# A change to a kernel

A Trainium2 kernel in raw Bass. Each change is traced through the code before it is run; then its result is given, and at the end why.

## The inputs

The reference program's inputs, by name, type and shape:

~~~text
x: float32 [4, 512, 512]
ctx_2048: float32 [4, 64, 512]
mask_BxS2_ik0: int32 [4, 64]
L0_xattn_Wq: float32 [512, 512]
L0_xattn_bq: float32 [512]
L0_xattn_Wk: float32 [512, 512]
L0_xattn_bk: float32 [512]
L0_xattn_Wv: float32 [512, 512]
L0_xattn_bv: float32 [512]
L0_xattn_Wo: float32 [512, 512]
L0_xattn_bo: float32 [512]
L0_xattn_ln_gamma: float32 [512]
L0_xattn_ln_beta: float32 [512]
L0_xattn_residual_scale: float32 []
L0_ffn_router_w: float32 [8, 512]
L0_ffn_down_w: float32 [8, 16, 512]
L0_ffn_up_w: float32 [8, 512, 16]
~~~

## The kernel

This version passes the check below. Parts that the changes do not touch are left out, as marked.

~~~python
from contextlib import ExitStack
import numpy as np
import concourse.bass as bass
from concourse import mybir
ALU = mybir.AluOpType
ACT = mybir.ActivationFunctionType
AX = mybir.AxisListType
F32 = mybir.dt.float32
F32R = mybir.dt.float32r
I32 = mybir.dt.int32
U8 = mybir.dt.uint8
P = 128
NH = 16
E = 8
EPS = 1e-5
RES_SCALE_MAX = 0.3
CLIP = 50.0
LIM = 10000.0
FLT_MAX = float(np.finfo(np.float32).max)
# ... lines 20 to 69 stand in the diff
    HD = H // NH
    EI = up_t.shape[0]
    EXP_I = EI // E
    KC = H // P
    NT = S // P
    NP = NH // 2
    VW = 2 * HD + 2
    FW = EI + E
    SCALE = 1.0 / float(np.sqrt(HD))
    EXP_HI = float(np.exp(np.float64(CLIP)))
# ... lines 80 to 88 stand in the diff
        def sb(name, shape, dt=F32):
            return stack.enter_context(nc.sbuf_tensor(name, shape, dt))
        def sem(name):
            return stack.enter_context(nc.semaphore(name))
        def split(name, shape):
# ... lines 94 to 105 stand in the diff
        dr_flat = dr_raw[:, :, :].rearrange("p k n -> p (k n)")
        vbd = dr_flat[:, 0:NP * VW].rearrange("p (n w) -> p n w", n=NP)
        ctx_words = KC * B * T // 4
        ctx_notnan, ctx_finite = (
            dr_flat[:, i * ctx_words:(i + 1) * ctx_words].bitcast(U8).rearrange("p (k n) -> p k n", k=KC)
            for i in range(2))
        dr_hl = sb("dr_hl", [P, KC, 2, FW], F32R)
        dr_hi, dr_lo = dr_hl[:, :, 0, :], dr_hl[:, :, 1, :]
        up_raw = sb("up_raw", [EI, H])
        up_hi, up_lo = split("up", [EI, H])
        compare = sb("compare", [P, 4, NT * E * E])
        ctx_clean = compare[:, :, :]
        k_hl = sb("k_hl", [P, 2, KC, B * T], F32R)
        kbd = sb("kbd", [P, 2 * KC, 2, 2 * T], F32R)
        vbd_all = sb("vbd_all", [P, B, NP, VW])
        q_hi, q_lo = split("q", [P, KC, S])
# ... lines 122 to 130 left out
        ctx_lim = hidden[:, 0:KC * B * T].rearrange("p (k n) -> p k n", k=KC)
        hidt_hi, hidt_lo = split("hidt", [EI, NT, P])
        ident = sb("ident", [P, P])
        least = sb("least", [P, E, E])
        ones_k = sb("ones_k", [33, P], F32R)
        ones_f = sb("ones_f", [33, P])
        bo_raw = hid_out[0:33, :]
        bo_hl = sb("bo_hl", [33, H], F32R)
        bo_hi32 = hidt_hi[0:33, :, :].rearrange("p t n -> p (t n)")
        gamma_bc = sb("gamma_bc", [P, H])
        gamma_rs = gamma_bc
        beta_bc = sb("beta_bc", [P, H])
        bv_bc = sb("bv_bc", [P, H])
        bq_sb = sb("bq_sb", [P, KC])
        bk_sb = sb("bk_sb", [P, KC])
        rs_raw = sb("rs_raw", [P, 1])
        act_first = sb("act_first", [P, 1])
        rs_sb = sb("rs_sb", [P, 1])
        rs_sq = sb("rs_sq", [P, 1])
        mask_sb = sb("mask_sb", [P, B], I32)
# ... lines 151 to 154 left out
        minus_half = sb("minus_half", [P, B * NT])
# ... lines 156 to 175 left out
        diff, beats = (compare[:, i, :].rearrange("p (t e f) -> p t e f", t=NT, e=E) for i in range(2))
        rank = sb("rank", [P, NT, E])
        kept = sb("kept", [P, NT, E])
        lsum = sb("lsum", [P, NT])
        lrec = sb("lrec", [P, NT])
        gate = sb("gate", [P, NT, E])
# ... lines 182 to 190 stand in the diff
        zeroed, ident_ok, half_ok, least_ok, ones_ok = (
            sem("zeroed"), sem("ident_ok"), sem("half_ok"), sem("least_ok"), sem("ones_ok"))
        bo_step, rs_step, mask_step, vones_ok = (
            sem("bo_step"), sem("rs_step"), sem("mask_step"), sem("vones_ok"))
        ctx_part, ctx_ok = sem("ctx_part"), sem("ctx_ok")
        wq_hi_ok, wq_lo_ok, wo_hi_ok, wo_lo_ok, ffn_hi_ok, ffn_lo_ok = [
            sem(n) for n in ("wq_hi_ok", "wq_lo_ok", "wo_hi_ok", "wo_lo_ok", "ffn_hi_ok", "ffn_lo_ok")]
        k_hi_ok, v_ok, kbd_ok, vbd_ok = sem("k_hi_ok"), sem("v_ok"), sem("kbd_ok"), sem("vbd_ok")
        ln_st_ok, ln_mv_ok, ln_ve_ok, ln_rstd_ok, hs_ok = (
            sem("ln_st_ok"), sem("ln_mv_ok"), sem("ln_ve_ok"), sem("ln_rstd_ok"), sem("hs_ok"))
        hst_hi_ok, q_hi_ok = sem("hst_hi_ok"), sem("q_hi_ok")
        exp_ok, probs_ok = sem("exp_ok"), sem("probs_ok")
        rz_ok = sem("rz_ok")
        attt_hi_ok = sem("attt_hi_ok")
        xb_ok = sem("xb_ok")
        d_st_ok, d_mv_ok, d_ve_ok, d_rstd_ok, x1_ok = (
            sem("d_st_ok"), sem("d_mv_ok"), sem("d_ve_ok"), sem("d_rstd_ok"), sem("x1_ok"))
        n_st_ok, n_mv_ok, n_ve_ok, n_rstd_ok, x1n_ok, x1t_hi_ok = (
            sem("n_st_ok"), sem("n_mv_ok"), sem("n_ve_ok"), sem("n_rstd_ok"), sem("x1n_ok"), sem("x1t_hi_ok"))
        tanh_ok, cross_ok, lmax_ok, lsub_ok, lexp_ok = (
            sem("tanh_ok"), sem("cross_ok"), sem("lmax_ok"), sem("lsub_ok"), sem("lexp_ok"))
        diff_ok, beats_ok, rank_ok, kept_ok, lsum_ok, lrec_ok, gate_ok, hid_ok, hidg_ok, hidt_hi_ok = [
            sem(n) for n in ("diff_ok", "beats_ok", "rank_ok", "kept_ok", "lsum_ok", "lrec_ok", "gate_ok",
                             "hid_ok", "hidg_ok", "hidt_hi_ok")]
        block = stack.enter_context(nc.Block())
        def wide(w):
# ... lines 217 to 251 stand in the diff
                n = len(pairs)
                for i, (w, m) in enumerate(pairs):
                    last = pe.matmul(dst, w, m, start=start and i == 0, stop=stop and i == n - 1)
                return last
            def three(hi_w, lo_w, hi_m, lo_m):
                return [(hi_w, hi_m), (hi_w, lo_m), (lo_w, hi_m)]
            def take(ring, part, use, free=mm_free):
                freed = ring.freed(part, use)
                if freed:
                    pe.wait_ge(exp_ok if freed[0] else free, freed[1])
                return ring.bank(part, use)
            def transposes(part, use, src):
                bank = ps_t[take(ring_t, part, use, t_free)]
                for c in range(len(src)):
                    mmi = pe.transpose(bank[:, c * P:(c + 1) * P], src[c], ident[:, :])
                mmi.then_inc(t_full, 1)
            def chunks(buffer, t):
                return [buffer[:, t, c * P:(c + 1) * P] for c in range(KC)]
            def hs_transpose(part, bb, t):
                pe.wait_ge(hs_ok, NT * bb + t + 1)
                transposes(part, f"h{t}", chunks(hs, t))
            def query(part, m):
                k = take(ring_r, part, CHUNK[m])
                if m == 0:
                    pe.wait_ge(t_free, ring_t.count(part, "h3"))
                pairs = []
                for c in range(KC):
# ... lines 279 to 291 stand in the diff
                c, i = p // 2, p % 2
                passes(ps_r[k][:, :],
                       three(kbd[:, c, i, :], kbd[:, KC + c, i, :], q_hi[:, c, :], q_lo[:, c, :])).then_inc(s_full, 1)
            def weigh(b, t, g):
                k = take(ring_v, b, f"v{t}{g}", v_free)
                if t == 0:
                    pe.wait_ge(probs_ok, NP * b + 4 * g + 4)
                for i in range(4):
                    p = 4 * g + i
                    mmi = pe.matmul(ps_v[k][:, i * VW:(i + 1) * VW], probs[:, p, t * P:(t + 1) * P],
                                    vbd[:, p, :], start=True, stop=True)
                mmi.then_inc(v_full, 1)
            def att_transpose(b, t):
                pe.wait_ge(v_free, ring_v.count(b, f"v{t}1"))
                transposes(b, f"c{t}", chunks(att, t))
            def project(b, t):
                pe.wait_ge(t_free, ring_t.count(b, f"c{t}"))
# ... lines 309 to 316 left out
            def down(part, j):
                for t in (2 * j, 2 * j + 1):
                    k = take(ring_v, part, f"f{t}", v_free)
                    pe.wait_ge(t_free, ring_t.count(part, f"n{t}"))
                    both, cross = ps_v[k][:, 0:2 * FW], ps_v[k][:, FW:2 * FW]
                    for c in range(KC):
                        last = c == KC - 1
                        if last:
                            pe.matmul(cross, x1t_lo[:, t, c, :], dr_hi[:, c, :], start=False, stop=False)
                        mmi = pe.matmul(both, x1t_hi[:, t, c, :], dr_hl[:, c, :, :].rearrange("p a n -> p (a n)"),
# ... lines 327 to 329 left out
                    mmi.then_inc(v_full, 1)
# ... lines 331 to 333 left out
            def up(part, t):
                if t % 2 == 0:
                    pe.wait_ge(t_free, ring_t.count(part, f"a{t // 2}"))
                k = take(ring_r, part, f"U{t}")
                passes(ps_r[k][:, :], three(hidt_hi[:, t, :], hidt_lo[:, t, :], up_hi[:, :], up_lo[:, :])
                       ).then_inc(mm_full, 1)
            def step(b, experts=True, ahead=True):
                pe.wait_ge(kbd_ok, 4 * (b + 1))
                scores(b, 0)
                scores(b, 1)
                if experts:
                    x1n_transpose(b, b - 1, 0)
                    x1n_transpose(b, b - 1, 1)
                scores(b, 2)
# ... lines 348 to 353 stand in the diff
                if experts:
                    down(b, 0)
                pe.wait_ge(mm_free, ring_r.count(b, "q3"))
# ... lines 357 to 364 left out
                if ahead:
                    hs_transpose(b, b + 1, 2)
                    hs_transpose(b, b + 1, 3)
                weigh(b, 1, 0)
                weigh(b, 1, 1)
                if experts:
                    x1n_transpose(b, b - 1, 2)
# ... lines 372 to 381 stand in the diff
                    hid_transpose(b, b - 1, 0)
                weigh(b, 3, 0)
# ... lines 384 to 393 left out
                elif experts:
# ... lines 395 to 397 left out
                project(b, 2)
                project(b, 3)
# ... lines 400 to 427 stand in the diff
            x1n_transpose(AFTER, B - 1, 1)
            down(AFTER, 0)
# ... lines 430 to 439 left out
        def _(act):
            def hi(part, use, dst, done):
                act.wait_ge(t_full, ring_t.count(part, use))
                c = dst.shape[1]
# ... lines 444 to 454 stand in the diff
                               bias=ln_bias[:, bass.ds(tile, 1)], scale=ln_rstd[:, bass.ds(tile, 1)]
                               ).then_inc(hs_ok, 1)
            def x1_norm(bb, t):
                act.wait_ge(n_rstd_ok, 2 * (NT * bb + t + 1))
                act.activation(x1n[:, t, :], xs[:, NT * bb + t, :], ACT.Identity, bias=n_bias[:, t:t + 1],
                               scale=n_rstd[:, t:t + 1]).then_inc(x1n_ok, 1)
            def query_hi(part, m):
                act.wait_ge(mm_full, ring_r.count(part, CHUNK[m]))
                act.activation(q_hi[:, m, :], ps_r[ring_r.bank(part, CHUNK[m])][:, :], ACT.Identity,
                               bias=bq_sb[:, m:m + 1]).then_inc(q_hi_ok, 1)
            def key_hi(m):
                act.wait_ge(mm_full, ring_r.count(BEFORE, f"K{m}"))
                act.activation(k_hl[:, 0, m, :], ps_r[ring_r.bank(BEFORE, f"K{m}")][:, 0:B * T], ACT.Identity,
                               bias=bk_sb[:, m:m + 1]).then_inc(k_hi_ok, 1)
# ... lines 469 to 472 left out
            def hs_hi(part, t):
                hi(part, f"h{t}", hst_hi[:, t, :, :], hst_hi_ok)
# ... lines 475 to 496 left out
            def step(b, experts=True, ahead=True):
                exp_scores(b, 0)
                exp_scores(b, 1)
                if experts:
                    x1_hi(b, 0)
# ... lines 502 to 509 stand in the diff
                exp_scores(b, 4)
# ... lines 511 to 513 left out
                if ahead:
# ... lines 515 to 521 stand in the diff
                    hs_norm(b + 1, 2)
                    hs_norm(b + 1, 3)
                    hs_hi(b, 2)
                    hs_hi(b, 3)
                if experts:
# ... lines 527 to 539 left out
                if experts:
# ... lines 541 to 543 left out
                att_hi(b, 2)
# ... lines 545 to 593 stand in the diff
            x1_hi(AFTER, 1)
# ... lines 595 to 605 left out
        def _(dve):
# ... lines 607 to 609 left out
            def ln_stats(tiles):
                for t in tiles:
                    dve.bn_stats(ln_st[:, t, :], xs[:, t, :]).then_inc(ln_st_ok, 1)
                for t in tiles:
                    dve.wait_ge(ln_st_ok, t + 1)
                    dve.bn_aggr(ln_mv[:, t, :], ln_st[:, t, :]).then_inc(ln_mv_ok, 1)
                some = slice(tiles[0], tiles[-1] + 1)
                dve.wait_ge(ln_mv_ok, tiles[-1] + 1)
                dve.tensor_scalar(ln_ve[:, some], ln_mv[:, some, 1], EPS, None, ALU.add).then_inc(ln_ve_ok, 1)
                dve.tensor_scalar(ln_nm[:, some], ln_mv[:, some, 0], -1.0, None, ALU.mult).then_inc(ln_ve_ok, 1)
            def lo(part, use, dst, hi_part, hi_ok, n):
# ... lines 621 to 623 left out
                dve.tensor_tensor(dst, src, hi_part.bitcast(F32), ALU.subtract).then_inc(t_free, 1)
            def hs_lo(part, bb, t):
                lo(part, f"h{t}", hst_lo[:, t, :, :], hst_hi[:, t, :, :], hst_hi_ok, NT * bb + t + 1)
# ... lines 627 to 633 left out
            def query_lo(part, bb, m):
                dve.wait_ge(q_hi_ok, KC * bb + m + 1)
                dve.scalar_tensor_tensor(q_lo[:, m, :], ps_r[ring_r.bank(part, CHUNK[m])][:, :], bq_sb[:, m:m + 1],
                                         q_hi[:, m, :].bitcast(F32), ALU.add, ALU.subtract).then_inc(mm_free, 1)
            def key_lo(m):
                dve.wait_ge(k_hi_ok, m + 1)
                dve.scalar_tensor_tensor(k_hl[:, 1, m, :], ps_r[ring_r.bank(BEFORE, f"K{m}")][:, 0:B * T],
# ... lines 641 to 648 stand in the diff
                        src = bank[rows_in, :].rearrange("p (n s d) -> p n s d", s=2, d=HD)[:, :, s, :]
                        bias = bv_bc[rows_in, :].rearrange("p (n s d) -> p n s d", s=2, d=HD)[:, :, s, :]
                        final = (i, s) == (1, 1)
                        if final:
                            dve.wait_ge(v_ok, 3 * (j + 1))
                        dve.tensor_tensor(vbd_all[rows_out, 2 * j + i, :, s * HD:(s + 1) * HD], src, bias, ALU.add
                                          ).then_inc(mm_free if final else v_ok, 1)
# ... lines 656 to 659 left out
            def normalise(b, halves):
                def values_of(half):
                    return ps_v[ring_v.bank(b, f"v{half}")][:, 0:4 * VW].rearrange("p (n w) -> p n w", n=4)
                def reciprocals(half):
                    t, g = int(half[0]), int(half[1])
                    dve.wait_ge(v_full, ring_v.count(b, f"v{half}"))
                    dve.reciprocal(rz[:, t, g, :, :], values_of(half)[:, :, 2 * HD:VW]).then_inc(rz_ok, 1)
                def product(half):
                    t, g = int(half[0]), int(half[1])
                    order = [u[1:] for u in V_STEP if u[0] == "v"]
# ... lines 670 to 680 left out
            def centre(b, tiles):
                bank = {t: ps_r[ring_r.bank(b, f"W{t}")] for t in tiles}
# ... lines 683 to 696 left out
            def residual(bb, tiles, centred):
                n = {t: NT * bb + t + 1 for t in tiles}
                x_tile = {t: xs[:, NT * bb + t, :] for t in tiles}
                dve.wait_ge(xb_ok, NT * bb + NT)
                for t in tiles:
                    dve.wait_ge(mm_free, centred[t])
                    dve.wait_ge(d_rstd_ok, n[t])
                    dve.scalar_tensor_tensor(x_tile[t], cen[:, t, :], d_rstd[:, t:t + 1], x_tile[t], ALU.mult, ALU.add
                                             ).then_inc(x1_ok, 1)
                for t in tiles:
                    hold(x1_ok, n[t])
                    dve.bn_stats(n_st[:, t, :], x_tile[t]).then_inc(n_st_ok, 1)
                for t in tiles:
                    hold(n_st_ok, n[t])
                    dve.bn_aggr(n_mv[:, t, :], n_st[:, t, :]).then_inc(n_mv_ok, 1)
                for t in tiles:
                    dve.wait_ge(n_mv_ok, n[t])
                    dve.tensor_scalar(n_nm[:, t:t + 1], n_mv[:, t, 0:1], -1.0, None, ALU.mult).then_inc(n_ve_ok, 1)
                    dve.tensor_scalar(n_ve[:, t:t + 1], n_mv[:, t, 1:2], EPS, None, ALU.add).then_inc(n_ve_ok, 1)
            def router(part, bb, j):
                n, ts = 2 * bb + j + 1, slice(2 * j, 2 * j + 2)
                for t in (2 * j, 2 * j + 1):
                    bank = ps_v[ring_v.bank(part, f"f{t}")]
# ... lines 720 to 728 left out
            def gating(part, bb, j):
# ... lines 730 to 753 left out
                dve.tensor_tensor(hidg[:, ts, :].rearrange("p t (e i) -> p t e i", e=E),
                                  hid[:, ts, :].rearrange("p t (e i) -> p t e i", e=E),
                                  gate[:, ts, :].unsqueeze(3).broadcast_to([P, 2, E, EXP_I]), ALU.mult
                                  ).then_inc(hidg_ok, 1)
            def finish(part, bb, t):
                dve.wait_ge(mm_full, ring_r.count(part, f"U{t}"))
# ... lines 760 to 766 stand in the diff
                if experts:
                    last_residual(b)
                query_lo(b, b, 2)
                if experts:
# ... lines 771 to 782 stand in the diff
                normalise(b, ["00", "01"])
                if ahead:
                    hs_lo(b, b + 1, 2)
                    hs_lo(b, b + 1, 3)
                normalise(b, ["10", "11"])
                if experts:
                    x1_lo(b, b - 1, 2)
                    x1_lo(b, b - 1, 3)
                if experts:
# ... lines 792 to 808 stand in the diff
                    gating(b, b - 1, 1)
# ... lines 810 to 822 left out
                else:
# ... lines 824 to 827 left out
                    residual(b, (0, 1), {t: ring_r.count(b, f"W{t}") for t in (0, 1)})
                    centre(b, (2,))
# ... lines 830 to 877 stand in the diff
            dve.tensor_copy(ones_k[:, :], ones_f[:, :]).then_inc(ones_ok, 1)
# ... lines 879 to 898 stand in the diff
            x1_lo(AFTER, B - 1, 1)
# ... lines 900 to 915 left out
        def _(pool):
# ... lines 917 to 923 left out
            def add_beta(bb):
                for t in range(NT):
                    xt = xs[:, NT * bb + t, :]
                    pool.tensor_tensor(xt, xt, beta_bc[:, :], ALU.add).then_inc(xb_ok, 1)
# ... lines 928 to 941 left out
            def rivals(part, bb, j):
# ... lines 943 to 945 left out
                pool.wait_ge(v_free, ring_v.count(part, f"f{2 * j + 1}"))
                pool.tensor_tensor(diff[:, ts, :, :], other, mine, ALU.subtract).then_inc(diff_ok, 1)
            def step(b, experts=True, ahead=True):
# ... lines 949 to 951 left out
                if ahead:
                    pool.wait_ge(hs_ok, NT * (b + 2))
                    add_beta(b + 1)
                if experts:
                    rivals(b, b - 1, 1)
                if not experts:
                    ln_power(3, slice(2 * NT, 3 * NT))
                    ln_power(4, slice(3 * NT, B * NT))
# ... lines 960 to 989 stand in the diff
                               ).then_inc(ffn_lo_ok, 1)
# ... lines 991 to 999 stand in the diff
            rivals(AFTER, B - 1, 0)
# ... lines 1001 to 1003 left out
def kernel(x, ctx_2048, mask_BxS2_ik0, L0_xattn_Wq, L0_xattn_bq, L0_xattn_Wk, L0_xattn_bk, L0_xattn_Wv, L0_xattn_bv,
# ... lines 1005 to 1009 left out
    H = x.shape[-1]
# ... lines 1011 to 1035 left out
~~~

## The check

Each version is built for the chip and then run in the instruction-level simulator with its race detector on. The run must end, and the outputs must be finite and agree with the reference within bounds. A version can fail by a data race, a semaphore race, a deadlock, NaN or inf, wrong values, a read of memory that it has not written, or a refusal by the build. The simulator fills memory that was never written with NaN and refuses most reads of bytes that still belong to an earlier tile.

## Change 1, to the kernel above

~~~diff
--- before.py
+++ after.py
@@ -20,50 +20,31 @@
 FLT_MIN = float(np.finfo(np.float32).tiny)
 R_STEP = ["S0", "S1", "S2", "S3", "q2", "q3", "S4", "S5", "S6", "S7", "Q0", "W0", "W1", "Q1", "U0", "U1", "U2", "U3",
           "W2", "W3"]
+R_FIRST = ["S0", "S1", "S2", "S3", "q2", "q3", "V0", "S4", "S5", "S6", "S7", "Q0", "V1", "W0", "W1", "Q1", "W2", "W3"]
+R_LAST = ["S0", "S1", "S2", "S3", "q2", "q3", "S4", "S5", "S6", "S7", "W0", "W1", "U0", "U1", "W2", "W3", "U2", "U3"]
+R_BEFORE = ["K0", "K1", "K2", "K3", "Q0", "Q1"]
 T_STEP = ["n0", "n1", "h0", "h1", "h2", "h3", "n2", "n3", "c0", "c1", "a0", "c2", "c3", "a1"]
 V_STEP = ["f0", "f1", "v00", "v01", "v10", "v11", "v20", "v21", "f2", "f3", "v30", "v31"]
-R_LAST = ["S0", "S1", "S2", "S3", "q2", "q3", "S4", "S5", "S6", "S7", "W0", "W1", "U0", "U1", "W2", "W3", "U2", "U3"]
-R_BEFORE = ["Q0", "Q1", "K0", "K1", "K2", "K3", "V0", "V1"]
-T_BEFORE = ["h0", "h1", "h2", "h3"]
-NEXT, PREVIOUS = "Qh", "nfaU"
 CHUNK = ["Q0", "Q1", "q2", "q3"]
 BEFORE, AFTER = -1, 4
+def steps_of(order, first="", last=""):
+    parts = {b: list(order) for b in range(AFTER)}
+    parts[0] = [u for u in order if u[0] not in first]
+    parts[AFTER - 1] = [u for u in order if u[0] not in last]
+    return parts
 class Ring:
-    def __init__(self, banks, order, before=(), apart="", last=()):
+    def __init__(self, banks, parts, apart=""):
         self.banks = banks
         self.apart = apart
-        steps = range(AFTER)
-        self.parts = {BEFORE: list(before)}
-        for b in steps:
-            self.parts[b] = [u for u in order if not (b == steps[0] and u[0] in PREVIOUS)
-                             and not (b == steps[-1] and u[0] in NEXT)]
-        self.parts[steps[-1]] = list(last) or self.parts[steps[-1]]
-        self.parts[AFTER] = [u for u in order if u[0] in PREVIOUS]
-        self.all = [(part, u) for part, uses in self.parts.items() for u in uses]
+        self.all = [(part, u) for part in sorted(parts) for u in parts[part]]
     def bank(self, part, use):
-        if isinstance(part, int):
-            return self.all.index((part, use)) % self.banks
-        first, second = self.bank(1, use), self.bank(2, use)
-        assert first == second
-        return first
+        return self.all.index((part, use)) % self.banks
     def count(self, part, use):
-        if isinstance(part, int):
-            apart = use[0] == self.apart
-            return sum((u[0] == self.apart) == apart for _, u in self.all[:self.all.index((part, use)) + 1])
-        first, second = self.count(1, use), self.count(2, use)
-        return (part - 1) * (second - first) + first
-    def count_before(self, part, use):
-        if isinstance(part, int):
-            return self.count(part - 1, use)
-        first, second = self.count(0, use), self.count(1, use)
-        return (part - 1) * (second - first) + first
+        apart = use[0] == self.apart
+        return sum((u[0] == self.apart) == apart for _, u in self.all[:self.all.index((part, use)) + 1])
     def freed(self, part, use):
-        if isinstance(part, int):
-            at = self.all.index((part, use)) - self.banks
-            return None if at < 0 else (self.all[at][1][0] == self.apart, self.count(*self.all[at]))
-        (kind, first), (same_kind, second) = self.freed(1, use), self.freed(2, use)
-        assert kind == same_kind
-        return kind, (part - 1) * (second - first) + first
+        at = self.all.index((part, use)) - self.banks
+        return None if at < 0 else (self.all[at][1][0] == self.apart, self.count(*self.all[at]))
 def build(nc, x, ctx_t, mask_t, wq_t, bq, wk_t, bk, wv_t, bv, wo_t, bo, gamma, beta, rs, router_t, down_t, up_t, out):
     B, S, H = x.shape
     T = ctx_t.shape[1] // B
@@ -80,9 +61,11 @@
     EXP_LO = float(np.exp(np.float64(-CLIP)))
     ONE = 1.0 + 1e-8
     assert T * 2 == P and H % P == 0 and S == NT * P and HD == 32 and NT == 4 and EI == P
-    ring_r = Ring(4, R_STEP, R_BEFORE, apart="S", last=R_LAST)
-    ring_t = Ring(2, T_STEP, T_BEFORE)
-    ring_v = Ring(2, V_STEP)
+    ring_r = Ring(4, {BEFORE: R_BEFORE, 0: R_FIRST, 1: R_STEP, 2: R_STEP, 3: R_LAST,
+                      AFTER: [f"U{t}" for t in range(NT)]}, apart="S")
+    ring_t = Ring(2, {BEFORE: ["h0", "h1", "h2", "h3"], **steps_of(T_STEP, "na", "h"),
+                      AFTER: ["n0", "n1", "n2", "n3", "a0", "a1"]})
+    ring_v = Ring(2, {**steps_of(V_STEP, "f"), AFTER: ["f0", "f1", "f2", "f3"]})
     assert B == AFTER
     stack = ExitStack()
     with stack:
@@ -94,12 +77,13 @@
             return sb(name + "_hi", shape, F32R), sb(name + "_lo", shape, F32R)
         xs = sb("xs", [P, B * NT, H])
         stage = sb("stage", [P, 2 * KC, H])
-        wq_raw, wo_raw, probs = stage[:, 0:KC, :], stage[:, KC:, :], stage[:, :, :]
+        wq_raw, probs = stage[:, 0:KC, :], stage[:, :, :]
+        wv_raw, wo_raw = xs[:, 2 * NT:2 * NT + KC, :], xs[:, 3 * NT:3 * NT + KC, :]
         wk = sb("wk", [P, KC, H])
         att, x1n = wk, wk
-        wv = sb("wv", [P, KC, H])
-        hs, cen = wv, wv
-        ctx_sb = wo_raw[:, 0:2, :].rearrange("p a n -> p (a n)").rearrange("p (k n) -> p k n", k=KC)
+        hs = sb("hs", [P, KC, H])
+        cen = hs
+        ctx_sb = stage[:, KC:KC + 2, :].rearrange("p a n -> p (a n)").rearrange("p (k n) -> p k n", k=KC)
         wq_hi, wq_lo = split("wq", [P, KC, H])
         wo_hi, wo_lo = split("wo", [P, KC, H])
         dr_raw = sb("dr_raw", [P, KC, FW])
@@ -182,9 +166,11 @@
         def banks(name, n):
             return [stack.enter_context(nc.psum_tensor(f"{name}{i}", [P, 512], F32)) for i in range(n)]
         ps_r, ps_t, ps_v = banks("ps_r", 4), banks("ps_t", 2), banks("ps_v", 2)
-        x0_in, x0b_in, x1_in, xr_in, ctx_in, wq_in, wk_in, wv_in, wo_in, ffn_in, small_in, mask_in = [
-            sem(n) for n in ("x0_in", "x0b_in", "x1_in", "xr_in", "ctx_in", "wq_in", "wk_in", "wv_in", "wo_in",
-                             "ffn_in", "small_in", "mask_in")]
+        x0_in, x0b_in, x1_in, x2_in, x3_in, ctx_in, wq_in, wk_in, wv_in, wo_in, ffn_in = [
+            sem(n) for n in ("x0_in", "x0b_in", "x1_in", "x2_in", "x3_in", "ctx_in", "wq_in", "wk_in", "wv_in", "wo_in",
+                             "ffn_in")]
+        bqk_in, mask_in, rs_bo_in, bv_in, gamma_in, beta_in = [
+            sem(n) for n in ("bqk_in", "mask_in", "rs_bo_in", "bv_in", "gamma_in", "beta_in")]
         stored = sem("stored")
         mm_full, mm_free, t_full, t_free = sem("mm_full"), sem("mm_free"), sem("t_full"), sem("t_free")
         s_full, v_full, v_free = sem("s_full"), sem("v_full"), sem("v_free")
@@ -217,35 +203,39 @@
             return w.rearrange("(k p) n -> p k n", p=P)
         x_tiles = x.rearrange("b (t p) h -> p (b t) h", p=P)
         out_tiles = out.rearrange("b (t p) h -> p (b t) h", p=P)
-        SMALL = 16 * 8
+        def rows(v, n):
+            return v.rearrange("(a h) -> a h", a=1).broadcast_to([n, H])
         @block.sync
         def _(sp):
+            sp.dma_start(ctx_sb[:, :, :], wide(ctx_t)).then_inc(ctx_in, 16)
             sp.dma_start(xs[:, 0:2, :], x_tiles[:, 0:2, :]).then_inc(x0_in, 16)
+            sp.dma_start(wk[:, :, :], wide(wk_t)).then_inc(wk_in, 16)
             sp.dma_start(xs[:, 2:NT, :], x_tiles[:, 2:NT, :]).then_inc(x0b_in, 16)
             sp.dma_start(wq_raw[:, :, :], wide(wq_t)).then_inc(wq_in, 16)
-            sp.dma_start(ctx_sb[:, :, :], wide(ctx_t)).then_inc(ctx_in, 16)
-            sp.dma_start(wk[:, :, :], wide(wk_t)).then_inc(wk_in, 16)
-            sp.dma_start(xs[:, NT:2 * NT, :], x_tiles[:, NT:2 * NT, :]).then_inc(x1_in, 16)
-            sp.wait_ge(t_full, NT)
-            sp.dma_start(wv[:, :, :], wide(wv_t)).then_inc(wv_in, 16)
-            sp.wait_ge(ctx_ok, 1)
+            sp.dma_start(wv_raw[:, :, :], wide(wv_t)).then_inc(wv_in, 16)
             sp.dma_start(wo_raw[:, :, :], wide(wo_t)).then_inc(wo_in, 16)
+            sp.dma_start(bv_bc[:, :], rows(bv, P)).then_inc(bv_in, 16)
+            sp.wait_ge(ctx_ok, 2)
             sp.dma_start(dr_raw[:, :, 0:EI], wide(down_t)).then_inc(ffn_in, 16)
             sp.dma_start(dr_raw[:, :, EI:FW], wide(router_t)).then_inc(ffn_in, 16)
             sp.dma_start(up_raw[:, :], up_t).then_inc(ffn_in, 16)
-            sp.dma_start(xs[:, 2 * NT:, :], x_tiles[:, 2 * NT:, :]).then_inc(xr_in, 16)
+            sp.dma_start(xs[:, NT:2 * NT, :], x_tiles[:, NT:2 * NT, :]).then_inc(x1_in, 16)
+            sp.dma_start(gamma_bc[:, :], rows(gamma, P)).then_inc(gamma_in, 16)
+            sp.dma_start(beta_bc[:, :], rows(beta, P)).then_inc(beta_in, 16)
+            sp.wait_ge(wo_lo_ok, KC)
+            sp.dma_start(xs[:, 3 * NT:, :], x_tiles[:, 3 * NT:, :]).then_inc(x3_in, 16)
+            sp.wait_ge(mm_full, ring_r.count(0, "V1"))
+            sp.dma_start(xs[:, 2 * NT:3 * NT, :], x_tiles[:, 2 * NT:3 * NT, :]).then_inc(x2_in, 16)
             def store(part, bb):
                 for t in range(NT):
                     sp.wait_ge(mm_free, ring_r.count(part, f"U{t}"))
                     sp.dma_start(out_tiles[:, bass.ds(NT * bb + t, 1), :],
                                  xs[:, bass.ds(NT * bb + t, 1), :]).then_inc(stored, 16)
-            with sp.Fori(1, B - 1, 1) as b:
+            for b in range(1, B - 1):
                 store(b, b - 1)
             store(B - 1, B - 2)
             store(AFTER, B - 1)
             sp.wait_ge(stored, 16 * B * NT)
-        def rows(v, n):
-            return v.rearrange("(a h) -> a h", a=1).broadcast_to([n, H])
         @block.tensor
         def _(pe):
             def passes(dst, pairs, start=True, stop=True):
@@ -279,13 +269,18 @@
                     cols = slice(m * P, (m + 1) * P)
                     pairs += three(wq_hi[:, c, cols], wq_lo[:, c, cols], hst_hi[:, :, c, :], hst_lo[:, :, c, :])
                 passes(ps_r[k][:, :], pairs).then_inc(mm_full, 1)
-            def keys(m):
-                k = take(ring_r, BEFORE, f"K{m}")
-                passes(ps_r[k][:, 0:B * T], [(wk[:, c, m * P:(m + 1) * P], ctx_clean[:, c, :]) for c in range(KC)]
-                       ).then_inc(mm_full, 1)
+            def keys(half):
+                for m in range(KC):
+                    bank = ps_r[ring_r.bank(BEFORE, f"K{m}")]
+                    chunks_in = (2 * half, 2 * half + 1)
+                    mmi = passes(bank[:, 0:B * T],
+                                 [(wk[:, c, m * P:(m + 1) * P], ctx_clean[:, c, :]) for c in chunks_in],
+                                 start=half == 0, stop=half == 1)
+                    if half == 1:
+                        mmi.then_inc(mm_full, 1)
             def values(j):
-                k = take(ring_r, BEFORE, f"V{j}")
-                passes(ps_r[k][:, :], [(ctx_clean[:, c, j * P:(j + 1) * P], wv[:, c, :]) for c in range(KC)]
+                k = take(ring_r, 0, f"V{j}")
+                passes(ps_r[k][:, :], [(ctx_clean[:, c, j * P:(j + 1) * P], wv_raw[:, c, :]) for c in range(KC)]
                        ).then_inc(mm_full, 1)
             def scores(b, p):
                 k = take(ring_r, b, f"S{p}")
@@ -348,6 +343,9 @@
                 scores(b, 3)
                 query(b, 2)
                 query(b, 3)
+                if not experts:
+                    pe.wait_ge(wv_in, 16)
+                    values(0)
                 pe.wait_ge(mm_free, ring_r.count(b, "q2"))
                 scores(b, 4)
                 scores(b, 5)
@@ -372,10 +370,17 @@
                     x1n_transpose(b, b - 1, 3)
                 if ahead:
                     query(b, 0)
+                if not experts:
+                    values(1)
                 att_transpose(b, 0)
                 att_transpose(b, 1)
                 weigh(b, 2, 0)
                 weigh(b, 2, 1)
+                if not experts:
+                    pe.wait_ge(wo_hi_ok, KC)
+                    pe.wait_ge(wo_lo_ok, KC)
+                    pe.wait_ge(bo_step, 3)
+                    pe.wait_ge(ones_ok, 1)
                 project(b, 0)
                 if experts:
                     down(b, 1)
@@ -400,28 +405,24 @@
                 if not ahead:
                     up(b, 2)
                     up(b, 3)
+            pe.wait_ge(wk_in, 16)
+            pe.wait_ge(ctx_ok, 1)
+            keys(0)
             pe.wait_ge(ident_ok, 1)
-            for t in range(NT):
-                hs_transpose(BEFORE, 0, t)
+            hs_transpose(BEFORE, 0, 0)
+            hs_transpose(BEFORE, 0, 1)
+            pe.wait_ge(ctx_ok, 2)
+            keys(1)
+            hs_transpose(BEFORE, 0, 2)
+            hs_transpose(BEFORE, 0, 3)
             pe.wait_ge(wq_hi_ok, KC)
             pe.wait_ge(wq_lo_ok, KC)
             for m in range(2):
                 query(BEFORE, m)
-            pe.wait_ge(ctx_ok, 1)
-            pe.wait_ge(wk_in, 16)
-            for m in range(KC):
-                keys(m)
-            pe.wait_ge(wv_in, 16)
-            for j in range(2):
-                values(j)
-            pe.wait_ge(wo_hi_ok, KC)
-            pe.wait_ge(wo_lo_ok, KC)
-            pe.wait_ge(bo_step, 3)
-            pe.wait_ge(ones_ok, 1)
             step(0, experts=False)
             pe.wait_ge(ffn_hi_ok, 2)
             pe.wait_ge(ffn_lo_ok, 2)
-            with pe.Fori(1, B - 1, 1) as b:
+            for b in range(1, B - 1):
                 step(b)
             step(B - 1, ahead=False)
             x1n_transpose(AFTER, B - 1, 0)
@@ -444,11 +445,11 @@
                 act.copy(dst, ps_t[ring_t.bank(part, use)][:, 0:c * P].rearrange("p (c n) -> p c n", c=c)
                          ).then_inc(done, 1)
             def hs_norm(bb, t):
-                if isinstance(bb, int) and bb == 0:
+                if bb == 0:
                     act.wait_ge(ln_rstd_ok, 2 * (t // 2) + 2)
                 else:
-                    act.wait_ge(ln_rstd_ok, 6 if isinstance(bb, int) and bb == 1 else 10)
-                if not (isinstance(bb, int) and bb < 2):
+                    act.wait_ge(ln_rstd_ok, 4 + 2 * bb)
+                if bb >= 2:
                     act.wait_ge(x1_ok, NT * (bb - 2) + t + 1)
                 tile = NT * bb + t
                 act.activation(hs[:, t, :], xs[:, bass.ds(tile, 1), :], ACT.Identity,
@@ -502,8 +503,19 @@
                     x1_hi(b, 1)
                 exp_scores(b, 2)
                 exp_scores(b, 3)
+                if not experts:
+                    act.wait_ge(wo_in, 16)
+                    wo_high(0)
+                    wo_high(1)
                 query_hi(b, 2)
+                if not experts:
+                    wo_high(2)
+                    wo_high(3)
                 query_hi(b, 3)
+                if not experts:
+                    act.wait_ge(ffn_in, 48)
+                    act.copy(dr_hi[:, :, :], dr_raw[:, :, :]).then_inc(ffn_hi_ok, 1)
+                    act.copy(up_hi[:, :], up_raw[:, :]).then_inc(ffn_hi_ok, 1)
                 if ahead:
                     hs_norm(b + 1, 0)
                     hs_norm(b + 1, 1)
@@ -515,7 +527,7 @@
                     hs_hi(b, 0)
                     hs_hi(b, 1)
                 if not experts:
-                    act.wait_ge(mm_free, ring_r.count(BEFORE, "V1"))
+                    act.wait_ge(mm_free, ring_r.count(0, "V0"))
                     act.wait_ge(ffn_lo_ok, 1)
                     value_copy(0)
                 if ahead:
@@ -545,49 +557,48 @@
                 att_hi(b, 3)
                 if ahead:
                     act.wait_ge(v_full, ring_v.count(b, "v31"))
+                    if not experts:
+                        act.wait_ge(mm_free, ring_r.count(0, "V1"))
                     value_copy(b + 1)
                     query_hi(b, 1)
                 if experts:
                     hid_hi(b, 1)
                 x1_norm(b, 0)
                 x1_norm(b, 1)
+            def wo_high(c):
+                act.copy(wo_hi[:, c, :], wo_raw[:, c, :]).then_inc(wo_hi_ok, 1)
             act.wait_ge(rs_step, 1)
             act.activation(act_first[:, :], exp_min[:, :], ACT.Exp)
+            act.dma_start(bk_sb[:, :], bk).then_inc(bqk_in, 16)
+            act.dma_start(bq_sb[:, :], bq).then_inc(bqk_in, 16)
+            for half in range(2):
+                act.dma_start(mask_sb[half * T:(half + 1) * T, :], mask_t).then_inc(mask_in, 16)
+            act.dma_start(rs_raw[:, :], rs.broadcast_to([P, 1])).then_inc(rs_bo_in, 16)
+            act.dma_start(bo_raw[0:1, :], rows(bo, 1)).then_inc(rs_bo_in, 16)
+            act.dma_start(bo_raw[32:33, :], rows(bo, 1)).then_inc(rs_bo_in, 16)
             hs_norm(0, 0)
             hs_norm(0, 1)
             hs_hi(BEFORE, 0)
+            hs_hi(BEFORE, 1)
             hs_norm(0, 2)
-            hs_hi(BEFORE, 1)
             hs_norm(0, 3)
+            act.wait_ge(wq_in, 16)
+            for c in range(KC):
+                act.copy(wq_hi[:, c, :], wq_raw[:, c, :]).then_inc(wq_hi_ok, 1)
             hs_hi(BEFORE, 2)
             hs_hi(BEFORE, 3)
-            act.dma_start(bq_sb[:, :], bq).then_inc(small_in, 16)
-            act.dma_start(bk_sb[:, :], bk).then_inc(small_in, 16)
-            act.dma_start(rs_raw[:, :], rs.broadcast_to([P, 1])).then_inc(small_in, 16)
-            act.dma_start(bo_raw[0:1, :], rows(bo, 1)).then_inc(small_in, 16)
-            act.dma_start(bo_raw[32:33, :], rows(bo, 1)).then_inc(small_in, 16)
-            for half in range(2):
-                act.dma_start(mask_sb[half * T:(half + 1) * T, :], mask_t).then_inc(mask_in, 16)
-            act.dma_start(gamma_bc[:, :], rows(gamma, P)).then_inc(small_in, 16)
-            act.dma_start(beta_bc[:, :], rows(beta, P)).then_inc(small_in, 16)
-            act.dma_start(bv_bc[:, :], rows(bv, P)).then_inc(small_in, 16)
-            act.wait_ge(small_in, SMALL)
-            for m in range(2):
-                query_hi(BEFORE, m)
-            act.wait_ge(wo_in, 16)
-            for c in range(KC):
-                act.copy(wo_hi[:, c, :], wo_raw[:, c, :]).then_inc(wo_hi_ok, 1)
-                key_hi(c)
-            act.wait_ge(ffn_in, 48)
-            act.copy(dr_hi[:, :, :], dr_raw[:, :, :]).then_inc(ffn_hi_ok, 1)
+            act.wait_ge(bqk_in, 32)
+            for m in range(KC):
+                key_hi(m)
+            query_hi(BEFORE, 0)
             act.wait_ge(zeroed, 7)
             act.wait_ge(mm_free, ring_r.count(BEFORE, "K3"))
             key_blocks(0)
-            act.copy(up_hi[:, :], up_raw[:, :]).then_inc(ffn_hi_ok, 1)
+            query_hi(BEFORE, 1)
             act.wait_ge(wq_lo_ok, KC)
-            act.wait_ge(wo_lo_ok, KC)
+            act.wait_ge(ctx_ok, 2)
             step(0, experts=False)
-            with act.Fori(1, B - 1, 1) as b:
+            for b in range(1, B - 1):
                 step(b)
             step(B - 1, ahead=False)
             x1_hi(AFTER, 0)
@@ -641,8 +652,8 @@
                                          bk_sb[:, m:m + 1], k_hl[:, 0, m, :].bitcast(F32), ALU.add, ALU.subtract
                                          ).then_inc(mm_free, 1)
             def value_blocks(j):
-                bank = ps_r[ring_r.bank(BEFORE, f"V{j}")]
-                dve.wait_ge(mm_full, ring_r.count(BEFORE, f"V{j}"))
+                bank = ps_r[ring_r.bank(0, f"V{j}")]
+                dve.wait_ge(mm_full, ring_r.count(0, f"V{j}"))
                 for i in range(2):
                     for s in range(2):
                         rows_in, rows_out = slice(i * T, (i + 1) * T), slice(s * T, (s + 1) * T)
@@ -760,7 +771,7 @@
                 xt = xs[:, NT * bb + t, :]
                 dve.tensor_tensor(xt, ps_r[ring_r.bank(part, f"U{t}")][:, :], xt, ALU.add).then_inc(mm_free, 1)
             def last_residual(part):
-                residual(part - 1, (2, 3), {t: ring_r.count_before(part, f"W{t}") for t in (2, 3)})
+                residual(part - 1, (2, 3), {t: ring_r.count(part - 1, f"W{t}") for t in (2, 3)})
             def step(b, experts=True, ahead=True):
                 for p in range(4):
                     clip(b, p)
@@ -771,12 +782,19 @@
                     x1_lo(b, b - 1, 0)
                     x1_lo(b, b - 1, 1)
                 query_lo(b, b, 3)
+                if not experts:
+                    dve.wait_ge(bv_in, 16)
+                    dve.wait_ge(vones_ok, 2)
+                    value_blocks(0)
                 clip(b, 4)
                 clip(b, 5)
                 if experts:
                     router(b, b - 1, 0)
                 clip(b, 6)
                 clip(b, 7)
+                if not experts:
+                    dve.wait_ge(gamma_in, 16)
+                    dve.tensor_scalar(gamma_rs[:, :], gamma_bc[:, :], rs_sb[:, :], None, ALU.mult).then_inc(rs_step, 1)
                 if ahead:
                     hs_lo(b, b + 1, 0)
                     hs_lo(b, b + 1, 1)
@@ -792,17 +810,21 @@
                     gating(b, b - 1, 0)
                 if ahead:
                     query_lo(b, b + 1, 0)
+                if not experts:
+                    value_blocks(1)
                 att_lo(b, 0)
                 att_lo(b, 1)
                 if not experts:
-                    dve.wait_ge(xr_in, 16)
+                    dve.wait_ge(x2_in, 16)
                     ln_stats(range(2 * NT, 3 * NT))
                 normalise(b, ["20", "21"])
                 if experts:
                     router(b, b - 1, 1)
                     hid_lo(b, b - 1, 0)
                 else:
+                    dve.wait_ge(x3_in, 16)
                     ln_stats(range(3 * NT, B * NT))
+                    dve.wait_ge(rs_step, 5)
                 centre(b, (0,))
                 normalise(b, ["30", "31"])
                 if experts:
@@ -830,48 +852,50 @@
                     centre(b, (3,))
             dve.memset(exp_min[:, :], EXP_LO).then_inc(rs_step, 1)
             dve.memset(eps_sb[:, :], EPS).then_inc(rs_step, 1)
-            dve.wait_ge(x0_in, 16)
-            ln_stats(range(2))
-            dve.wait_ge(x0b_in, 16)
-            ln_stats(range(2, NT))
             def wq_low(c):
                 dve.wait_ge(wq_hi_ok, c + 1)
                 dve.tensor_tensor(wq_lo[:, c, :], wq_raw[:, c, :], wq_hi[:, c, :].bitcast(F32), ALU.subtract
                                   ).then_inc(wq_lo_ok, 1)
-            dve.wait_ge(wq_in, 16)
+            def clean(half):
+                cs, n = slice(2 * half, 2 * half + 2), 4 * half
+                dve.tensor_scalar(ctx_finite[:, cs, :], ctx_sb[:, cs, :], 0.0, 0.0, ALU.mult, ALU.is_equal
+                                  ).then_inc(ctx_part, 1)
+                dve.tensor_scalar(ctx_lim[:, cs, :], ctx_sb[:, cs, :], -LIM, LIM, ALU.max, ALU.min
+                                  ).then_inc(ctx_part, 1)
+                dve.tensor_tensor(ctx_notnan[:, cs, :], ctx_sb[:, cs, :], ctx_sb[:, cs, :], ALU.is_equal
+                                  ).then_inc(ctx_part, 1)
+                dve.wait_ge(ctx_part, n + 3)
+                dve.copy_predicated(ctx_clean[:, cs, :], ctx_notnan[:, cs, :], ctx_lim[:, cs, :]).then_inc(ctx_part, 1)
+                dve.wait_ge(ctx_part, n + 4)
+                dve.copy_predicated(ctx_clean[:, cs, :], ctx_finite[:, cs, :], ctx_sb[:, cs, :]).then_inc(ctx_ok, 1)
+            dve.wait_ge(ctx_in, 16)
+            dve.wait_ge(zeroed, 1)
+            clean(0)
+            dve.wait_ge(x0_in, 16)
+            ln_stats(range(2))
+            clean(1)
+            dve.wait_ge(x0b_in, 16)
+            ln_stats(range(2, NT))
+            hs_lo(BEFORE, 0, 0)
+            hs_lo(BEFORE, 0, 1)
             for c in range(KC):
-                dve.tensor_copy(wq_hi[:, c, :], wq_raw[:, c, :]).then_inc(wq_hi_ok, 1)
-            wq_low(0)
-            wq_low(1)
-            hs_lo(BEFORE, 0, 0)
-            wq_low(2)
-            hs_lo(BEFORE, 0, 1)
-            wq_low(3)
+                wq_low(c)
             hs_lo(BEFORE, 0, 2)
             hs_lo(BEFORE, 0, 3)
-            dve.wait_ge(ctx_in, 16)
-            dve.tensor_scalar(ctx_lim[:, :, :], ctx_sb[:, :, :], -LIM, LIM, ALU.max, ALU.min).then_inc(ctx_part, 1)
-            dve.tensor_tensor(ctx_notnan[:, :, :], ctx_sb[:, :, :], ctx_sb[:, :, :], ALU.is_equal
-                              ).then_inc(ctx_part, 1)
-            dve.tensor_scalar(ctx_finite[:, :, :], ctx_sb[:, :, :], 0.0, 0.0, ALU.mult, ALU.is_equal
-                              ).then_inc(ctx_part, 1)
-            dve.wait_ge(zeroed, 3)
-            dve.wait_ge(ctx_part, 3)
-            dve.copy_predicated(ctx_clean[:, :, :], ctx_notnan[:, :, :], ctx_lim[:, :, :]).then_inc(ctx_part, 1)
-            dve.wait_ge(ctx_part, 4)
-            dve.copy_predicated(ctx_clean[:, :, :], ctx_finite[:, :, :], ctx_sb[:, :, :]).then_inc(ctx_ok, 1)
-            dve.wait_ge(small_in, SMALL)
+            dve.wait_ge(bqk_in, 32)
+            for m in range(KC):
+                key_lo(m)
             query_lo(BEFORE, 0, 0)
-            dve.tensor_scalar(rs_sb[:, :], rs_raw[:, :], 0.0, RES_SCALE_MAX, ALU.max, ALU.min).then_inc(rs_step, 1)
-            dve.wait_ge(rs_step, 3)
-            dve.tensor_scalar(rs_sq[:, :], rs_sb[:, :], rs_sb[:, :], None, ALU.mult).then_inc(rs_step, 1)
-            dve.tensor_scalar(gamma_rs[:, :], gamma_bc[:, :], rs_sb[:, :], None, ALU.mult).then_inc(rs_step, 1)
-            query_lo(BEFORE, 0, 1)
             dve.wait_ge(mask_in, 32)
             dve.tensor_scalar(attend[:, :], mask_sb[:, :], 0.5, None, ALU.is_gt).then_inc(mask_step, 1)
             dve.wait_ge(mask_step, 1)
             dve.tensor_scalar(exp_max[:, :], attend[:, :], EXP_HI - EXP_LO, EXP_LO, ALU.mult, ALU.add
                               ).then_inc(mask_step, 1)
+            query_lo(BEFORE, 0, 1)
+            dve.wait_ge(rs_bo_in, 48)
+            dve.tensor_scalar(rs_sb[:, :], rs_raw[:, :], 0.0, RES_SCALE_MAX, ALU.max, ALU.min).then_inc(rs_step, 1)
+            dve.wait_ge(rs_step, 3)
+            dve.tensor_scalar(rs_sq[:, :], rs_sb[:, :], rs_sb[:, :], None, ALU.mult).then_inc(rs_step, 1)
             dve.wait_ge(zeroed, 5)
             dve.tensor_copy(bo_hl[0:1, :], bo_raw[0:1, :]).then_inc(bo_step, 1)
             dve.tensor_copy(bo_hi32[32:33, :], bo_raw[32:33, :]).then_inc(bo_step, 1)
@@ -879,20 +903,11 @@
             dve.wait_ge(bo_step, 2)
             dve.tensor_tensor(bo_hl[32:33, :], bo_raw[32:33, :], bo_hi32[32:33, :].bitcast(F32), ALU.subtract
                               ).then_inc(bo_step, 1)
-            for c in range(KC):
-                dve.wait_ge(wo_hi_ok, c + 1)
-                dve.tensor_tensor(wo_lo[:, c, :], wo_raw[:, c, :], wo_hi[:, c, :].bitcast(F32), ALU.subtract
-                                  ).then_inc(wo_lo_ok, 1)
-                key_lo(c)
             dve.wait_ge(x1_in, 16)
             ln_stats(range(NT, 2 * NT))
-            dve.wait_ge(vones_ok, 2)
-            for j in range(2):
-                value_blocks(j)
             dve.wait_ge(mask_step, 2)
-            dve.wait_ge(rs_step, 5)
             step(0, experts=False)
-            with dve.Fori(1, B - 1, 1) as b:
+            for b in range(1, B - 1):
                 step(b)
             step(B - 1, ahead=False)
             x1_lo(AFTER, B - 1, 0)
@@ -960,30 +975,30 @@
                 residual_powers(b, (0, 1))
                 x1_powers(b, (0, 1))
                 residual_powers(b, (2, 3))
-            pool.memset(minus_half[:, :], -0.5).then_inc(half_ok, 1)
+            pool.memset(ctx_clean[:, :, :], 0.0).then_inc(zeroed, 1)
             pool.memset(ident[:, :], 0.0).then_inc(zeroed, 1)
             pool.memset(least[:, :, :], -FLT_MIN).then_inc(zeroed, 1)
-            pool.memset(ctx_clean[:, :, :], 0.0).then_inc(zeroed, 1)
             pool.wait_ge(zeroed, 3)
             pool.affine_select(out=ident[:, :], in_=ident[:, :], compare_op=ALU.not_equal, fill=1.0, base=0,
                                pattern=[[-1, P]], channel_multiplier=1).then_inc(ident_ok, 1)
+            pool.affine_select(out=least[:, :, :], in_=least[:, :, :], compare_op=ALU.is_gt, fill=0.0, base=0,
+                               pattern=[[1, E], [-1, E]], channel_multiplier=0).then_inc(least_ok, 1)
+            pool.memset(minus_half[:, :], -0.5).then_inc(half_ok, 1)
+            pool.memset(ones_f[:, :], 1.0).then_inc(zeroed, 1)
+            pool.memset(bo_hl[:, :].bitcast(F32), 0.0).then_inc(zeroed, 1)
+            pool.memset(kbd[:, :, :, :].bitcast(F32), 0.0).then_inc(zeroed, 1)
             pool.wait_ge(half_ok, 1)
             ln_power(0, slice(0, 2))
             ln_power(1, slice(2, NT))
-            pool.affine_select(out=least[:, :, :], in_=least[:, :, :], compare_op=ALU.is_gt, fill=0.0, base=0,
-                               pattern=[[1, E], [-1, E]], channel_multiplier=0).then_inc(least_ok, 1)
-            pool.memset(ones_f[:, :], 1.0).then_inc(zeroed, 1)
-            pool.memset(bo_hl[:, :].bitcast(F32), 0.0).then_inc(zeroed, 1)
-            pool.memset(kbd[:, :, :, :].bitcast(F32), 0.0).then_inc(zeroed, 1)
             pool.memset(vbd_all[:, :, :, :], 0.0).then_inc(zeroed, 1)
             pool.wait_ge(zeroed, 7)
             for s in range(2):
                 pool.memset(vbd_all[s * T:(s + 1) * T, :, :, 2 * HD + s], ONE).then_inc(vones_ok, 1)
-            pool.wait_ge(vones_ok, 2)
-            pool.wait_ge(small_in, SMALL)
-            pool.wait_ge(hs_ok, NT)
-            add_beta(0)
             ln_power(2, slice(NT, 2 * NT))
+            for c in range(KC):
+                pool.wait_ge(wo_hi_ok, c + 1)
+                pool.tensor_tensor(wo_lo[:, c, :], wo_raw[:, c, :], wo_hi[:, c, :].bitcast(F32), ALU.subtract
+                                   ).then_inc(wo_lo_ok, 1)
             pool.wait_ge(ffn_in, 48)
             pool.wait_ge(ffn_hi_ok, 1)
             pool.tensor_tensor(dr_lo[:, :, :], dr_raw[:, :, :], dr_hi[:, :, :].bitcast(F32), ALU.subtract
@@ -991,9 +1006,12 @@
             pool.wait_ge(ffn_hi_ok, 2)
             pool.tensor_tensor(up_lo[:, :], up_raw[:, :], up_hi[:, :].bitcast(F32), ALU.subtract
                                ).then_inc(ffn_lo_ok, 1)
+            pool.wait_ge(beta_in, 16)
+            pool.wait_ge(hs_ok, NT)
+            add_beta(0)
             pool.wait_ge(least_ok, 1)
             step(0, experts=False)
-            with pool.Fori(1, B - 1, 1) as b:
+            for b in range(1, B - 1):
                 step(b)
             step(B - 1, ahead=False)
             x1_powers(B - 1, (2, 3))
~~~

### Trace

1. Hunks in order.
 - Ring tables: explicit lists per part, R_FIRST with V0 and V1 inside step 0, R_BEFORE with keys first; `count_before` goes.
 - `wv_raw`, `wo_raw` become xs tiles 8..11 and 12..15; `hs` has its own buffer of the old `wv` size.
 - Input semaphores are split: x2_in, x3_in, bqk_in, rs_bo_in, bv_in, gamma_in, beta_in.
 - SP reorders its loads, with waits on ctx_ok 2, wo_lo_ok, mm_full.
 - PE: keys in two halves; values and wo waits move into step 0.
 - ACT: wq_hi, wo_high, dr_hi, up_hi copies move; small DMAs move up.
 - DVE: context cleaning in halves; value blocks and gamma_rs move into step 0.
 - Pool: memsets reordered; wo_lo moves here. `Fori` loops become Python loops.

2. Ring indices. For ring_r, BEFORE is K0..K3 (0-3), Q0 4, Q1 5. Part 0: S0 6, S1 7, S2 8, S3 9, q2 10, q3 11, V0 12, S4..S7 13-16, Q0 17, V1 18, W0 19, W1 20, Q1 21, W2 22, W3 23. Part 1 starts at 24, bank 0. PE emits S0-S3, q2, q3, `values(0)`, S4.., `query(b, 0)`, `values(1)`, then projects. The non-S counts are K 1-4, Q0 5, Q1 6, q2 7, q3 8, V0 9, Q0 10, V1 11, W0 12. The printed PE and DVE places agree with that; the Q1 and W1 places are in left-out lines that kept their order.

3. Are banks freed properly? Q0 (index 4) follows K0 in bank 0: mm_free 1 from `key_lo(0)`. S2 follows Q0 (mm_free 5), S3 follows Q1 (6), V0 follows S2 (exp_ok). S7 (index 16) follows V0: mm_free 9, the `final` increment of `value_blocks(0)`, which DVE issues before `clip(b, 4)`. V1 follows S5 by exp_ok; W2 follows V1 at mm_free 11, and `value_blocks(1)` precedes `centre(b, (0,))`. `keys` has no `take`, but its four banks are first uses. T and V lists equal the old filtered lists: part 0 without n, a or f, part 3 without h.

4. Split accumulation in `keys`. Half 0 has `start=half == 0` on chunk 0 and half 1 continues with start False. Between them PE writes only ps_t banks, and each K group has its own 2 KiB bank, so no other start clears its bits. The Trainium skill, PSUM page, states that a start clears only the bank it writes. mm_full rises only in half 1, so ACT cannot read a partial sum.

5. Cleaning in halves. ctx_part reaches 3 then 4 in half 0, and 7 then 8 in half 1: `n + 3` and `n + 4` with n = 4 match. ctx_ok becomes 1, then 2. `dve.wait_ge(zeroed, 1)` needs the ctx_clean memset, now the first Pool memset; each Pool core takes instructions in order and completion needs all eight cores, so a later memset cannot supply the first count. ctx_words is 256, so the two masks take words 0..511 of dr_raw's 544; the dr_raw DMA follows `sp.wait_ge(ctx_ok, 2)`, after the last mask read. PE's `keys(0)` touches chunks 0, 1 while DVE writes 2, 3.
 ctx_lim lives in `hidden` and bo_raw in `hid_out`; the declarations are left out. In the earlier code the bo DMA and the ctx_lim write were already unordered, so their disjointness does not depend on this change.

6. xs as staging. Can x3 overwrite wo_raw while it is read? `sp.wait_ge(wo_lo_ok, KC)` follows Pool's four subtracts, each after `pool.wait_ge(wo_hi_ok, c + 1)`, so both readers are done. Can x2 overwrite wv_raw? mm_full 11 is V1's own increment; matmuls complete in program order, so V0 and V1 have read. PE waited wv_in first, ordering the two DMAs. The first readers of the real x tiles wait x2_in and x3_in in DVE, and `hs_norm` for bb = 2, 3 waits ln_rstd 8, 10, behind ln_power 3 and 4.

7. Stage. probs covers wq_raw and ctx_sb. ACT waits wq_lo_ok 4 and ctx_ok 2 before step 0; its own wq_hi copies finish before `wq_low` can raise wq_lo_ok. wk becomes att only after key results have passed to DVE. ctx_clean is compare, whose diff is first written in step 1 behind v_free f1, far after `value_blocks(1)`.

8. Small operands. bq, bk: ACT and DVE both wait bqk_in 32, the full sum of two DMAs. bo and rs: rs_bo_in 48 for three. bv_in precedes `value_blocks(0)`, beta_in precedes `add_beta(0)`. rs_step: 1, 2 memsets, 3 rs_sb, 4 rs_sq, 5 gamma_rs; gamma_rs follows gamma_in, and `dve.wait_ge(rs_step, 5)` stands before the first `centre`. zeroed 5 covers ones_f (4) and bo_hl (5); kbd is 6, vbd_all 7.

9. Does the prologue deadlock? PE: keys(0) needs wk and clean(0). h0, h1 need hs_norm 0, 1. keys(1) needs clean(1), which DVE runs without PE. h2 needs t_free 1 from hs_lo 0, placed before wq_low. ACT runs hs_hi 0, 1 before hs_norm 2, whose ln_power(1) is on Pool behind ln_stats 2, 3, which DVE issues before hs_lo. wq_low waits on ACT's copies, which wait only wq_in and hs_norm. Q0 needs key_lo(0), wq halves and h3; all precede it. zeroed 7 needs ln_power 0, 1 only. This chain runs out.

10. Step 0 chain. ACT's wo_high needs wo_in and exp of S3. Pool's wo_lo follows ln_power(2), fed by `ln_stats(range(NT, 2 * NT))` before DVE enters the step. ACT then waits ffn_in, issued by SP before its wo_lo wait. Pool's dr_lo gives ffn_lo_ok 1, and mm_free 9 comes from DVE, so `value_copy(0)` proceeds; V0 holds batches 0 and 1 (2j + i). DVE's x2_in wait needs SP past wo_lo_ok and mm_full 11; PE reaches V1 before `att_transpose(b, 0)`. `value_copy(1)` waits mm_free V1, issued earlier by DVE. PE's wo waits before `project` depend on nothing later. Pool's ln_power 3 and 4 follow both ln_stats, which precede `centre`. No cycle appears.

11. Did vbd overwrite dr_raw early? ffn_lo_ok 1 covers Pool, and through Pool's `pool.wait_ge(ffn_hi_ok, 1)` ACT's dr_hi copy too; both readers close. up_raw is separate.

12. Operand legality. Pool's wo_lo reads and writes SBUF only, in the form of dr_lo. ACT writes wq_hi as it writes wo_hi. fp32 meets fp32 in values: ctx_clean with wv_raw. `rows` is defined before ACT uses it, `wo_high` before step runs. Buffer space is unchanged: hs replaces wv.

13. Unrolled loops: b = 1, 2 give integer banks and counts. last_residual at b = 1 uses count(0, "W2"), from the correct part. hs_norm thresholds 6, 8, 10 match five ln_power pairs.

14. Weighing: no fault was found in the printed lines. The riskiest access is the x2 load over wv_raw, closed by `sp.wait_ge(mm_full, ring_r.count(0, "V1"))`, with the x3 load closed by wo_lo_ok. What remains open is the left-out lines. The forecast is a pass.

Verdict before the run: it passes the check (chance of passing: 86 in 100).

### Result

The version failed with a data race.

~~~text
RaceCondition: Single-core race (core 0)
READ(q_lo) without proper synchronization with prior op WRITE(q_lo) which is DVE instruction #37, but this READ is only synchronized with DVE instructions through #36.
Prior Instruction I-1901 : DVE TensorScalarPtr wait:S[q_hi_ok]>=1 out=[dt.float32r@q_lo_set:[[2048, 128], [1, 512]]] in=[dt.float32@ps_r0_set:[[512, 128], [1, 512]], dt.float32@bq_sb_set:[[4, 128], [1, 1]], dt.float32@q_hi_set:[[2048, 128], [1, 512]]] op0=AluOpType.add reverse0=False op1=AluOpType.subtract reverse1=False apply_transpose=False is_tensor_scalar_addr=False is_scalar_tensor_tensor=True is_tensor_tensor_scan=False negate_second_output=False  update:S[mm_free]++1
Current Instruction I-180 :  PE Matmult out=[dt.float32@ps_r2_set:[[512, 128], [1, 512]]] in=[dt.float32r@q_lo_set:[[2048, 128], [1, 512]], dt.float32r@kbd_set:[[2048, 128], [1, 128]]] start_tensor_calc=False stop_tensor_calc=False tile_size=(128, 128) tile_position=(0, 0) 
~~~

## Trying a fix

PE's I-180 reads `q_lo` into ps_r2 while ordered behind DVE only through #36; #37, I-1901, is `query_lo(BEFORE, 0, 0)`, and #36 is `key_lo(3)`. The new `R_BEFORE` puts S0 at index 6, bank 2, so `take` waits for K2 alone, mm_free 3. `kbd_ok` adds ACT's wait for K3, mm_free 4. The query rests are counts 5 and 6. The old order put K0 to V1 behind Q0 and Q1, so bank waits covered both. S2 has the same slip: it reads query chunk 1, whose rest is count 6, but its bank wait is Q0's 5. A repair must order S0 after count 5 and S2 after 6. One PE wait for Q1 before step 0 does both, since DVE issues the rests in order; later steps are already covered by their bank waits.

~~~diff
--- before.py
+++ after.py
@@ -420,4 +420,5 @@
             for m in range(2):
                 query(BEFORE, m)
+            pe.wait_ge(mm_free, ring_r.count(BEFORE, "Q1"))
             step(0, experts=False)
             pe.wait_ge(ffn_hi_ok, 2)
~~~

Count 6 comes from `query_lo(BEFORE, 0, 1)`, after both ACT copies and both DVE rests, so scores 0 to 3 read finished query chunks. ACT and DVE issue all of that before their step 0 and need no score for it, so no cycle arises and no count changes. The remaining risk is a second fault hidden until now, in the staging over `xs` or in left-out lines; the printed waits there look closed. Chance of passing: 82 in 100.

The patched version failed with a data race.

~~~text
RaceCondition: Serialization hazard (Pool instruction with Q7 core 0 writing SBUF partitions 64-79 then Pool instruction with Q7 core 4 writing SBUF partitions 64-79): the earlier instruction is Pool instruction #21 and engine Pool is only synchronized with Pool instructions through #19 when the current instruction issues; two Q7 cores both reading, or both writing, the same 16 SBUF partitions at the same time can corrupt data and hang the Pool engine (seen on trn2 hardware). Make the Pool engine wait for the earlier instruction's completion before it issues the current one.
Earlier instruction:
I-2951 :  PL Memset out=[dt.float32@vbd_all_set+135233:[[2112, 64], [66, 32]]] mode=Const constant=1065353216  update:S[vones_ok]++1
Current instruction:
[cut]
~~~

### A second try, on top of the first

The first fault is gone; this Pool hazard, hidden behind it, now shows. The earlier instruction, I-2951, Pool #21, is the second memset of `vbd_all[s * T:(s + 1) * T, :, :, 2 * HD + s]`: its operand starts at partition 64, so core 0 writes 64-79. The current instruction is cut; its core 4 writes the same partitions, so its operand starts at 0. It is likely the first of `ln_power(2, ...)`, which the change placed right behind the loop. Pool last waited `zeroed` 7, raised by the `vbd_all` memset, likely #19; #20 and #21 raise only `vones_ok`. The change dropped `pool.wait_ge(vones_ok, 2)` there. Here a repair is to make Pool wait for that second memset, which starts off partition 0, before any later full-height operand; the dropped line does that. No other printed Pool operand starts off partition 0.

~~~diff
--- before.py
+++ after.py
@@ -996,4 +996,5 @@
             for s in range(2):
                 pool.memset(vbd_all[s * T:(s + 1) * T, :, :, 2 * HD + s], ONE).then_inc(vones_ok, 1)
+            pool.wait_ge(vones_ok, 2)
             ln_power(2, slice(NT, 2 * NT))
             for c in range(KC):
~~~

Both increments of `vones_ok` come from Pool's own memsets just before the wait, so it always ends, and afterwards no off-zero memset can still run beside `ln_power(2, ...)` or the `wo_lo` subtracts. The two memsets themselves touch separate halves. No count moves and no memory is added. What may still fail is a further fault behind this one, in the moved loads or in left-out lines. Chance of passing: 84 in 100.

The patched version passed the check.

The second message's current instruction is cut and the body of `ln_power` is left out, so naming `ln_power(2, ...)` as that instruction rests on the printed order of the calls; the unfinished memset and the missing wait do not rest on it. The pass confirms that both races are closed; no run tested the Pool wait without the PE wait, and the patched version was not run on a chip. It cures both faults. The PE wait holds S0 and S1 for count 6 where they need 5, giving up their overlap with `query_lo(BEFORE, 0, 1)`; a wait for Q0 before them and one for Q1 before `scores(b, 2)` would keep it.

## Why change 1 failed

The first rule is on the Trainium skill's architecture page: engines synchronize only through semaphores. In the passing kernel S0 waited for K2's count 5, above Q0's 1 and Q1's 2, so a wait meant for the bank covered `q_lo` too. A chip could therefore read stale `q_lo`, depending on timing.

The second rule is on the skill's GPSIMD page: consecutive Pool instructions are no barrier between the Q7 cores. The cores are counted from the operand's start partition, so two instructions with different starts can put two cores on the same 16 partitions. Before the change, the wait for both `vones_ok` counts stood between those memsets and the full-height operands.

The trace in hindsight. Step 3 is true as far as it goes but stopped short. It asked only whether each bank was free, and passed over S0 and S1. It never asked whether the `take` waits also covered the operands in `three(kbd[:, c, i, :], kbd[:, KC + c, i, :], q_hi[:, c, :], q_lo[:, c, :])`. Its own numbers for S2 and S3, beside the counts in step 2, pointed to the gap.

Step 9 followed the prologue only for deadlock and never asked what makes PE wait for `query_lo`. The printed order on DVE and ACT gave the answer.

Step 1 noted that the Pool memsets were reordered, but no step asked what the removed `pool.wait_ge(vones_ok, 2)` had ordered. Step 5 reasoned that each Pool core takes instructions in order, which does not keep one core behind another; the patched version puts that wait back.

Step 14's "no fault was found" and its choice of riskiest access fall with this. The ring indices and counts in step 2 recount correctly.

To carry over. When a ring's order is changed, check for each consumer not only that its bank-free wait frees the bank but that the same count still covers the operands it used to cover by accident. When a wait is removed, ask likewise what else it ordered, the cores of one engine included.
